# A change to a kernel

A Trainium2 kernel in raw Bass. Each change is traced through the code before it is run; then its result is given, and at the end why.

## The inputs

From the reference program:

~~~python
kernel_name = 'mk_conv_seq_d2_conv_nchw64_r4_22c021'
~~~

The reference program's inputs, by name, type and shape:

~~~text
x: float32 [8, 16, 64, 64]
L0_conv_ln_w: float32 [16]
L0_conv_ln_b: float32 [16]
L0_conv_dw_w: float32 [16, 1, 3, 3]
L0_conv_dw_b: float32 [16]
L0_conv_eca_w1: float32 [1, 1, 3]
L0_conv_eca_w2: float32 [1, 1, 3]
L0_conv_eca_w3: float32 [1, 1, 3]
L0_conv_eca_wc: float32 [1, 3, 3]
L0_conv_wq: float32 [16, 16]
L0_conv_wk: float32 [16, 16]
L0_conv_wv: float32 [16, 16]
L0_conv_down_w: float32 [8, 1, 2, 2]
L0_conv_down_b: float32 [8]
L0_conv_sa_w: float32 [1, 16]
L0_conv_sa_b: float32 [1]
L0_conv_po_w: float32 [16, 16]
L0_conv_po_b: float32 [16]
L1_conv_w_off: float32 [27, 16, 3, 3]
L1_conv_b_off: float32 [27]
L1_conv_w: float32 [16, 16, 3, 3]
L1_conv_b: float32 [16]
L1_conv_gamma: float32 [16]
L1_conv_beta: float32 [16]
~~~

## The kernel

This version passes the check below. Parts that the changes do not touch are left out, as marked.

~~~python
from contextlib import ExitStack
import numpy as np
import concourse.bass as bass
from concourse import mybir
F32 = mybir.dt.float32
BF16 = mybir.dt.bfloat16
ALU = mybir.AluOpType
ACT = mybir.ActivationFunctionType
AX = mybir.AxisListType
B, C, H, W = 8, 16, 64, 64
HW = H * W
P = B * C
# ... lines 13 to 17 left out
HE = H + SHIFT
K1 = WS * WS
K2 = (WS // 2) ** 2
CH = 512
NCH = HW // CH
RPC = CH // W
KK = 9
OC = 3 * KK
PAIRS = B // 2
BR = 4
NR = 2 * BR + 1
TOP = BR + 1
# ... lines 30 to 42 stand in the diff
    for name, n in spec:
        out[name] = (at, at + n)
        at += n
    return out, at
WCOL, NWC = _columns(_WCOLS)
RCOL, NRC = _columns(_RCOLS)
CCOL, NCC = _columns(_CCOLS)
def constants():
    c = np.zeros((P, NCC), np.float32)
    def put(name, a):
        c[:a.shape[0], CCOL[name][0]:CCOL[name][1]] = a.reshape(a.shape[0], -1)
    p = np.arange(P)
    bm = (p[:, None] // C == np.arange(B)).astype(np.float32)
    put("ident", np.eye(P, dtype=np.float32))
    put("bmask", bm)
    put("h0", bm * (p[:, None] % C < CS))
    put("h1", bm * (p[:, None] % C >= CS))
    put("ec", (p[:, None] % C == np.arange(C)).astype(np.float32))
# ... lines 61 to 68 stand in the diff
    put("xg", isx[:, None] * (np.arange(CH) % W)[None].astype(np.float32))
    put("jrel", np.tile(np.arange(NR) - float(BR), (P, 1)))
# ... lines 71 to 84 stand in the diff
        def sb(name, shape, dt=F32):
# ... lines 86 to 92 stand in the diff
        cst = sb("cst", [P, NCC])
        bcol = sb("bcol", [PAIRS * OC, 1])
        xp = sb("xp", [P, (H + 2) * (W + 2)])
# ... lines 96 to 102 stand in the diff
        flag = sb("flag", [1, 1], mybir.dt.int32)
        def cutter(name, n):
            region, at = sb(name, [P, n]), [0]
            def cut(k):
                if k is None:
                    at[0] = 0
                    return None
                at[0] += k
                assert at[0] <= n, (name, at[0], n)
                return region[:, at[0] - k:at[0]]
            return cut
        cut = cutter("region", 27680)
        xe = cut(HE * HE)
        qw = cut(HW)
        kw = cut(HW)
        vw = cut(HW)
        kv = cut(NWR * NWR * 2 * K2)
        x1 = cut(HW)
        ye = cut(HE * HE)
# ... lines 122 to 129 stand in the diff
        kb = cut2(2 * 2 * B * K1).rearrange("p (u w k) -> p u w k", u=2, w=2)
        kvb = cut2(2 * 2 * 2 * B * K2).rearrange("p (u w t k) -> p u w t k", u=2, w=2, t=2)
        ee = cut2(2 * B * (K1 + K2)).rearrange("p (u k) -> p u k", u=2)
        pts = cut2(2 * 5 * P).rearrange("p (u t k) -> p u t k", u=2, t=5)
        v0 = cut2(2 * 2 * P).rearrange("p (u w a b c) -> p u w a b c", u=2, w=2, a=4, b=2)
        v1 = cut2(2 * 2 * P).rearrange("p (u w k) -> p u w k", u=2, w=2)
        qs = cut2(2 * 2 * K1).rearrange("p (u w k) -> p u w k", u=2, w=2)
        vs = cut2(2 * 2 * 2 * K1).rearrange("p (u w d k) -> p u w d k", u=2, w=2, d=2)
        on = cut2(2 * P).rearrange("p (u k) -> p u k", u=2)
        sm = cut2(2 * 3 * 2 * B).rearrange("p (u t k) -> p u t k", u=2, t=3)
# ... lines 140 to 147 stand in the diff
        PS = ctx.enter_context(nc.psum_tensor("PS", [P, 8, 512], F32))
        def w_(name):
            return wr[:, WCOL[name][0]:WCOL[name][1]]
        def r_(name):
            return rp[:, RCOL[name][0]:RCOL[name][1]]
        def c_(name, parts=P):
            return cst[0:parts, CCOL[name][0]:CCOL[name][1]]
# ... lines 155 to 157 left out
        xe3, ye3, x13, xp3 = grid(xe, HE), grid(ye, HE), grid(x1, W), grid(xp[:, :], W + 2)
        x03 = grid(x0, W)
        img4 = img.rearrange("p (r k o) -> p r k o", k=KK, o=C)
        os4 = osam.rearrange("p (r g o) -> p r g o", g=PAIRS, o=C)
        aw4 = aw.rearrange("p (r k j) -> p r k j", k=KK, j=NR)
        mk4 = mk.rearrange("p (r g k) -> p r g k", g=PAIRS, k=KK)
        py4 = py.rearrange("p (r g k) -> p r g k", g=PAIRS, k=KK)
        kv4 = kv.rearrange("p (w t k) -> p w t k", t=2, k=K2)
        def mid(ap, n):
            return ap.unsqueeze(1).to_broadcast([ap.shape[0], n, ap.shape[1]])
        def end(ap, n):
            return ap.unsqueeze(len(ap.shape)).to_broadcast(list(ap.shape) + [n])
        def done(n, per=1):
            return (n + 3) * per
        def free(n, per=1):
            return (n + 1) * per
        x_in, w_in = sem("x_in"), sem("w_in")
        bd_ready, pads_ready = sem("bd_ready"), sem("pads_ready")
# ... lines 176 to 179 left out
        down_step, conv_step, eca_step = sem("down_step"), sem("conv_step"), sem("eca_step")
        eca_sum, eca_pre, eca_gate, eca_back = sem("eca_sum"), sem("eca_pre"), sem("eca_gate"), sem("eca_back")
        staged, s_ready, vt_ready, max_ready = sem("staged"), sem("s_ready"), sem("vt_ready"), sem("max_ready")
        sub_ready, exp_ready, sum_ready, rcp_ready = sem("sub_ready"), sem("exp_ready"), sem("sum_ready"), sem("rcp_ready")
        vt_out, pt_ready, pt_out, o_ready = sem("vt_out"), sem("pt_ready"), sem("pt_out"), sem("o_ready")
        on_ready, ot_ready, ye_out, yext_ready = sem("on_ready"), sem("ot_ready"), sem("ye_out"), sem("yext_ready")
# ... lines 186 to 196 stand in the diff
        u_ready, os_ready = sem("u_ready"), sem("os_ready")
        off_max, off_row, off_step, flag_ready = sem("off_max"), sem("off_row"), sem("off_step"), sem("flag_ready")
        abs_ready, part_ready = sem("abs_ready"), sem("part_ready")
# ... lines 200 to 217 stand in the diff
        def _(sp):
            sp.dma_start(x0, x.rearrange("b c h w -> (b c) (h w)")).then_inc(x_in, 16)
            for b in range(B):
                sp.dma_start(wr[C * b:C * (b + 1), :], wpack).then_inc(w_in, 16)
            sp.dma_start(rp[:, :], rpack.to_broadcast([P, NRC])).then_inc(w_in, 16)
# ... lines 223 to 248 stand in the diff
                             z[:, bass.ds(n * 1024, 1024)]).then_inc(stored, 16)
            sp.wait_ge(stored, 64)
        @block.gpsimd
        def _(pool):
            pool.memset(v0, 0.0).then_inc(pads_ready, 1)
            pool.memset(xp[:, :], 0.0).then_inc(pads_ready, 1)
# ... lines 255 to 263 left out
            with pool.Fori(0, 32 // 2) as step:
                i = step * 2
                for u in range(2):
# ... lines 267 to 271 left out
                    pool.tensor_tensor(
                        kb[:, u].rearrange("p w (b k) -> p w b k", b=B),
                        kw[:, bass.ds(n * 2 * K1, 2 * K1)].rearrange("p (w k) -> p w k", w=2).unsqueeze(2).to_broadcast([P, 2, B, K1]),
                        mid(c_("h0"), 2).unsqueeze(3).to_broadcast([P, 2, B, K1]), ALU.mult).then_inc(staged, 1)
                    pool.tensor_tensor(
                        kvb[:, u].rearrange("p w t (b k) -> p (w t) b k", b=B),
                        kv[:, bass.ds(n * 4 * K2, 4 * K2)].rearrange("p (w k) -> p w k", w=4).unsqueeze(2).to_broadcast([P, 4, B, K2]),
                        mid(c_("h1"), 4).unsqueeze(3).to_broadcast([P, 4, B, K2]), ALU.mult).then_inc(staged, 1)
            pool.wait_ge(ye_out, done(31))
# ... lines 281 to 352 stand in the diff
            v.tensor_scalar(bd[:, MEAN, :].rearrange("p (b c) -> p b c", b=B), end(bm, C), 1.0 / C, None, ALU.mult).then_inc(bd_ready, 1)
            for slot, name in ((WQ, "wq"), (WK, "wk"), (WV, "wv"), (PO, "po")):
                v.tensor_tensor(bd[:, slot, :].rearrange("p (b c) -> p b c", b=B), mid(w_(name), B), end(bm, C), ALU.mult).then_inc(bd_ready, 1)
            v.tensor_scalar(bd[:, SA, :].rearrange("p (b c) -> p b c", b=B), end(bm, C), w_("sa"), None, ALU.mult).then_inc(bd_ready, 1)
            for h in range(2):
                v.tensor_tensor(
                    woff[:, h].rearrange("p t (b k) -> p t b k", b=PAIRS),
# ... lines 360 to 366 stand in the diff
            with dve.Fori(0, NCH // 2) as step:
                i = step * 2
                for u in range(2):
                    n = i + u
                    rows = xe3[:, bass.ds(n * RPC, RPC), 0:W]
                    dve.wait_ge(mu_ready, done(n))
# ... lines 373 to 389 left out
            for tap in range(4):
                for t, src in enumerate((kw, vw)):
                    o = kv4[:, :, t, :].rearrange("p w (r s) -> p w r s", r=4)
                    s4 = src.rearrange("p (w r a s b) -> p a b w r s", r=4, a=2, s=4, b=2)[:, tap // 2, tap % 2]
                    if tap == 0:
                        ins = v.tensor_scalar(o, s4, w_("down")[:, 0:1], w_("down_b") if t == 0 else 0.0, ALU.mult, ALU.add)
                    else:
                        dve.wait_ge(down_step, 2 * tap - 1 + t)
                        ins = v.scalar_tensor_tensor(o, s4, w_("down")[:, tap:tap + 1], o, ALU.mult, ALU.add)
                    ins.then_inc(down_step, 1)
            taps = [(0, 0)] + [(dy, dx) for dy in (-1, 0, 1) for dx in (-1, 0, 1) if (dy, dx) != (0, 0)]
            for n, (dy, dx) in enumerate(taps):
                wcol = w_("dw")[:, 3 * (dy + 1) + dx + 1:3 * (dy + 1) + dx + 2]
                if n == 0:
                    ins = v.tensor_scalar(x13, xe3[:, 0:H, 0:W], wcol, w_("dw_b"), ALU.mult, ALU.add)
                else:
                    ra, rb, ca, cb = max(0, -dy), H - max(0, dy), max(0, -dx), W - max(0, dx)
                    dve.wait_ge(conv_step, n)
                    ins = v.scalar_tensor_tensor(x13[:, ra:rb, ca:cb], xe3[:, ra + dy:rb + dy, ca + dx:cb + dx], wcol,
# ... lines 409 to 418 left out
            for t in range(3):
                for j, d in enumerate((1, 2, 4)):
# ... lines 421 to 423 left out
                    if t == 0:
                        ins = v.tensor_scalar(zz, src, wc, None, ALU.mult)
# ... lines 426 to 494 left out
            with dve.Fori(0, NCH // 2) as step:
# ... lines 496 to 500 left out
                for u in range(2):
                    n = i + u
                    dve.wait_ge(po_ready, done(n))
                    v.scalar_tensor_tensor(xp3[:, bass.ds(n * RPC + 1, RPC), 1:1 + W], grid(PS[:, 2 + u, :], W), w_("po_b"),
                                           x03[:, bass.ds(n * RPC, RPC), :], ALU.add, ALU.add).then_inc(xl_ready, 1)
            with dve.Fori(0, NCH // 2) as step:
                i = step * 2
                for u in range(2):
# ... lines 509 to 524 stand in the diff
                    dve.wait_ge(aw_ready, p * NCH + NCH + LAST)
                    for r in range(RPC):
# ... lines 527 to 556 stand in the diff
                                ALU.add).then_inc(abs_ready, 1)
                with dve.Fori(0, PAIRS) as g:
                    with dve.Fori(0, NBLK) as band:
                        interpolate(g * NBLK + band, g, band)
                dve.wait_ge(os_ready, done(NBLK * PAIRS * H - 1))
            with dve.Fori(0, NCH // 2) as step:
# ... lines 563 to 577 left out
            with dve.Fori(0, 4) as n:
                dve.wait_ge(f_ready, n + 1)
                zc = z[:, bass.ds(n * 1024, 1024)]
                v.tensor_tensor(grid(zc, W), grid(zc, W), xp3[:, bass.ds(n * 16 + 1, 16), 1:1 + W], ALU.add).then_inc(r_ready, 1)
        @block.scalar
# ... lines 583 to 589 stand in the diff
                for u in range(2):
                    n = i + u
                    act.wait_ge(bd_ready, 11)
                    act.wait_ge(xc_ready, done(n))
                    act.wait_ge(var_ready, free(n))
# ... lines 595 to 647 left out
            with act.Fori(0, NCH // 2) as step:
                i = step * 2
                for u in range(2):
                    n = i + u
                    act.wait_ge(gate_ready, done(n))
                    act.wait_ge(tt_ready, free(n))
                    a.activation(two[:, u, CH:], PS[:, u, :], ACT.Sigmoid, bias=r_("sa_b")).then_inc(sg_ready, 1)
            with act.Fori(0, NCH // 2) as step:
# ... lines 656 to 661 stand in the diff
                                     PS[:, 4 + 2 * u + q, 0:4 * PAIRS * OC].rearrange("p (r g k) -> p r g k", r=4, k=OC)[:, :, :, 0:KK],
                                     ACT.Copy).then_inc(py_out, 1)
# ... lines 664 to 670 stand in the diff
                act.wait_ge(t_ready, free(n))
                act.wait_ge(ab_ready, done(n, 2))
# ... lines 673 to 702 stand in the diff
                    n = i + u
                    act.wait_ge(ot2_ready, done(n))
                    a.activation(z[:, bass.ds(n * CH, CH)], PS[:, u, :], ACT.Identity, bias=w_("b"),
                                 accum_out=small[:, bass.ds(n + 8, 1)]).then_inc(z_ready, 1)
            act.wait_ge(z_ready, done(NCH - 1))
# ... lines 708 to 716 left out
        def _(pe):
            def mm(o, l, r, start=True, stop=True):
                return nc.tensor.matmul(o, l, r, start=start, stop=stop)
# ... lines 720 to 750 left out
            def scores(n, u):
                pe.wait_ge(staged, done(n, 4))
                pe.wait_ge(sub_ready, 2 * n + 4)
                for w in range(2):
                    mm(PS[64 * w:64 * (w + 1), u, :], qs[:, u, w, :], kb[:, u, w, :])
                    ins = mm(PS[64 * w:64 * (w + 1), 2, 0:P], qs[:, u, w, :], kvb[:, u, w, 0, :])
# ... lines 757 to 762 left out
            def attend(n, u):
# ... lines 764 to 771 left out
                for w in range(2):
# ... lines 773 to 776 left out
                    ins = mm(PS[part, 3, P:2 * P], pts[:, u, 4, part], v1[:, u, w, :])
# ... lines 778 to 817 left out
            with pe.Fori(0, NCH // 2) as step:
                i = step * 2
                for u in range(2):
                    n = i + u
                    pe.wait_ge(om_out, free(n, 2))
                    for h in range(2):
                        for t in range(KK):
                            ins = mm(PS[0:PAIRS * OC, 2 * h + u, :], woff[:, h, t, :],
                                     xp3[:, bass.ds(n * RPC + t // 3, RPC), t % 3:t % 3 + W], start=t == 0, stop=t == KK - 1)
                        ins.then_inc(om_ready, 1)
                    pe.wait_ge(om_out, done(n, 2))
                    pe.wait_ge(py_out, free(n, 2))
                    pe.wait_ge(mk_out, free(n, 2))
                    for r in range(RPC):
                        for h in range(2):
# ... lines 833 to 843 stand in the diff
                pe.wait_ge(u_ready, free(n))
                for k in range(KK):
                    ins = mm(PS[:, 3 * u + k // 3, 144 * (k % 3):144 * (k % 3 + 1)], wt[:, u, k, :],
                             img4[:, bass.ds(y + k // 3 if band is None else band * NR + TOP, NR), k, :])
                ins.then_inc(t_ready, 1)
            pe.wait_ge(py_out, done(NCH - 1, 2))
# ... lines 850 to 868 stand in the diff
                    for r in range(RPC):
                        px(p * H + y0 + r + 1, y0 + r + 1)
                        taps(p * H + y0 + r, y0 + r, r % 2, band)
                for r in range(RPC):
                    y = H - RPC + r
# ... lines 874 to 880 stand in the diff
                    n = i + u
                    pe.wait_ge(ob_ready, done(n))
                    pe.wait_ge(z_ready, free(n))
                    for r in range(RPC):
                        for h in range(2):
                            ins = mm(PS[64 * h:64 * (h + 1), u, W * r:W * (r + 1)], two[:, u, 64 * r:64 * (r + 1)], ident[:, 64 * h:64 * (h + 1)])
# ... lines 887 to 891 left out
def kernel(**inputs):
# ... lines 893 to 906 left out
    rows = {"w1": a[L0 + "eca_w1"], "w2": a[L0 + "eca_w2"], "w3": a[L0 + "eca_w3"], "wc": a[L0 + "eca_wc"], "sa_b": a[L0 + "sa_b"]}
    consts, sel = constants()
# ... lines 909 to 921 left out
~~~

## The check

Each version is built for the chip and then run in the instruction-level simulator with its race detector on. The run must end, and the outputs must be finite and agree with the reference within bounds. A version can fail by a data race, a semaphore race, a deadlock, NaN or inf, wrong values, a read of memory that it has not written, or a refusal by the build. The simulator fills memory that was never written with NaN and refuses most reads of bytes that still belong to an earlier tile.

## Change 1, to the kernel above

~~~diff
--- before.py
+++ after.py
@@ -30,13 +30,14 @@
 NBLK = -(-H // NR)
 IR = TOP + NBLK * NR
 LN_EPS, BN_EPS = 1e-6, 1e-5
-SP3 = 32
+FOLD = 27
+AHEAD = NCH
 _WCOLS = [("wq", C), ("wk", C), ("wv", C), ("po", C), ("sa", 1), ("woff", KK * OC), ("w", KK * C),
           ("ln_w", 1), ("ln_b", 1), ("dw_b", 1), ("po_b", 1), ("dw", KK), ("down", 4), ("down_b", 1),
           ("b", 1), ("gamma", 1), ("beta", 1)]
 _RCOLS = [("w1", 3), ("w2", 3), ("w3", 3), ("wc", 9), ("sa_b", 1)]
 _CCOLS = [("ident", P), ("eps_ln", 1), ("eps_bn", 1), ("bmask", B), ("h0", B), ("h1", B), ("ec", C), ("bmt", P), ("osum", P),
-          ("negx", 1), ("m1", 1), ("m2", 1), ("kxadd", 1), ("xg", CH), ("jrel", NR),
+          ("negx", 1), ("kxadd", 1), ("xg", CH), ("jrel", NR),
           ("jabs", NBLK * NR), ("yabs", H * KK)]
 def _columns(spec):
     at, out = 0, {}
@@ -61,8 +62,6 @@
     put("bmt", bm.T)
     put("osum", (p[:, None] % C == p[None] % C).astype(np.float32))
     put("negx", -(p[:, None] % W).astype(np.float32))
-    put("m1", (p[:96, None] >= SP3).astype(np.float32))
-    put("m2", (p[:96, None] >= 2 * SP3).astype(np.float32))
     ch = np.arange(PAIRS * OC) % OC
     isx = (ch >= KK) & (ch < 2 * KK)
     put("kxadd", (isx * (ch % 3 - 1.0))[:, None].astype(np.float32))
@@ -71,14 +70,14 @@
     put("jabs", np.tile(np.arange(NBLK * NR) * 1.0, (P, 1)))
     y, k = np.meshgrid(np.arange(H), np.arange(KK), indexing="ij")
     put("yabs", np.tile((y + k // 3 - 1.0).reshape(1, -1), (P, 1)))
-    sel = np.zeros((96, KK, 2, W), np.float32)
+    sel = np.zeros((2, 3, KK, KK, 2, W), np.float32)
     for s in range(3):
         for h in range(2):
             for k in range(KK):
-                sel[s * SP3 + h * KK + k, k, h] = 1.0
+                sel[h, s, k, k, h] = 1.0
     put("eps_ln", np.full((P, 1), LN_EPS))
     put("eps_bn", np.full((P, 1), BN_EPS))
-    return c, sel.reshape(96, -1)
+    return c, sel.reshape(2 * 3 * KK, -1)
 def build(nc, x, wpack, rpack, boff, consts, selc, out):
     ctx = ExitStack()
     with ctx:
@@ -86,7 +85,7 @@
             return ctx.enter_context(nc.sbuf_tensor(name, shape, dt))
         def sem(name):
             return ctx.enter_context(nc.semaphore(name))
-        om_dram = nc.dram_tensor("om_scratch", (B * OC, HW), F32, kind="Internal").ap()
+        px_dram = nc.dram_tensor("px_scratch", (B, 3, KK, HW), BF16, kind="Internal").ap()
         x0t = sb("x0", [P, HW])
         wr = sb("wr", [P, NWC])
         rp = sb("rp", [P, NRC])
@@ -96,7 +95,7 @@
         bd = sb("bd", [P, 6, P])
         MEAN, WQ, WK, WV, PO, SA = range(6)
         woff = sb("woff", [P, 2, KK, PAIRS * OC])
-        selb = sb("selb", [96, KK, P], BF16)
+        selb = sb("selb", [2 * 3 * KK, KK, P], BF16)
         two = sb("two", [P, 2, 2 * CH])
         small = sb("small", [P, 64])
         ecab = sb("ecab", [B, 128])
@@ -122,8 +121,8 @@
         cut(None)
         img = cut(IR * KK * C)
         osam = cut(H * PAIRS * C)
-        st = cut(HW)
-        z = st
+        z = cut(HW)
+        sx = z[:, 0:HW // 2].bitcast(BF16)[0:2 * 3 * KK, :]
         aw = cut(H * KK * NR)
         mk = cut(H * PAIRS * KK)
         cut2 = cutter("region2", 7776)
@@ -140,8 +139,8 @@
         cut2(None)
         wt = cut2(2 * KK * P).rearrange("p (u k s) -> p u k s", u=2, k=KK)
         uu = cut2(2 * KK * NR * C).rearrange("p (u a o) -> p u a o", u=2, o=C)
-        sx = cut2(HW // 2).bitcast(BF16)
-        tmpb = cut2(HW // 8).bitcast(BF16)
+        spl = osam[:, 0:3 * 2 * CH].bitcast(BF16).rearrange("p (u s k) -> p u s k", u=2, s=3)
+        rest = osam[0:PAIRS * OC, 3 * 2 * CH:4 * 2 * CH]
         py = x0t[:, 0:H * PAIRS * KK]
         ab = x0t[:, H * PAIRS * KK:H * PAIRS * KK + 2 * KK * W].rearrange("p (u k) -> p u k", u=2)
         x0 = x0t[:, :]
@@ -186,11 +185,13 @@
         yc_ready, gate_ready, sg_ready, gx_ready = sem("yc_ready"), sem("gate_ready"), sem("sg_ready"), sem("gx_ready")
         tt_ready, po_ready, xl_ready = sem("tt_ready"), sem("po_ready"), sem("xl_ready")
         om_ready, om_out, tr_ready, py_out, mk_out = sem("om_ready"), sem("om_out"), sem("tr_ready"), sem("py_out"), sem("mk_out")
-        om_done = sem("om_done")
-        om_stored = [sem("om_stored0"), sem("om_stored1")]
+        hi_ready, rest_ready, mid_ready, lo_ready = sem("hi_ready"), sem("rest_ready"), sem("mid_ready"), sem("lo_ready")
+        px_done = sem("px_done")
+        px_stored = [sem("px_stored0"), sem("px_stored1")]
         zeros_ready = sem("zeros_ready")
         pool_turn = sem("pool_turn")
-        ox_in, ox_step, px_ready = sem("ox_in"), sem("ox_step"), sem("px_ready")
+        act_turn = sem("act_turn")
+        px_in, row_out, fold_ready = sem("px_in"), sem("row_out"), sem("fold_ready")
         is_ready, im_ready, im_out = sem("is_ready"), sem("im_ready"), sem("im_out")
         ad_ready, aa_ready, ar_ready, aw_ready = sem("ad_ready"), sem("aa_ready"), sem("ar_ready"), sem("aw_ready")
         bc_ready, ab_ready, wt_ready, t_ready = sem("bc_ready"), sem("ab_ready"), sem("wt_ready"), sem("t_ready")
@@ -200,18 +201,27 @@
         ob_ready, ot2_ready, z_ready, bn_step = sem("ob_ready"), sem("ot2_ready"), sem("z_ready"), sem("bn_step")
         bn_sum, bn_mean, bn_sq, bn_var, bn_std, bn_aff = [sem("bn_" + n) for n in "sum mean sq var std aff".split()]
         f_ready, r_ready, stored = sem("f_ready"), sem("r_ready"), sem("stored")
-        def branches(eng, passes):
+        def branches(eng, streams, passes):
             eng.wait_ge(flag_ready, 1)
             large = eng.value_load(flag[0:1, 0:1], min_val=0, max_val=1)
             with eng.If(large == 0):
-                with eng.Fori(0, PAIRS) as g:
-                    passes(g, g, None)
+                streams()
                 eng.nop()
             with eng.Else():
                 with eng.Fori(0, PAIRS) as g:
                     with eng.Fori(0, NBLK) as band:
                         passes(g * NBLK + band, g, band)
                 eng.nop()
+        def stream(eng, pair):
+            def chunks(f):
+                f(0, 0)
+                with eng.Fori(0, (NCH - 2) // 2) as i:
+                    f(2 * i + 1, 1)
+                    f(2 * i + 2, 0)
+                f(NCH - 1, 1)
+            with eng.Fori(0, PAIRS - 1) as g:
+                pair(g, False, chunks)
+            pair(PAIRS - 1, True, chunks)
         block = ctx.enter_context(nc.Block())
         LAST = 2
         @block.sync
@@ -223,26 +233,36 @@
             sp.dma_start(cst[:, :], consts).then_inc(w_in, 16)
             for b in range(PAIRS):
                 sp.dma_start(bcol[OC * b:OC * (b + 1), :], boff).then_inc(w_in, 16)
-            sp.dma_start(two[0:96, :, :].rearrange("p a b -> p (a b)")[:, 0:KK * P], selc).then_inc(w_in, 16)
-            sp.sem_inc(om_done, 2)
+            sp.dma_start(two[0:2 * 3 * KK, :, :].rearrange("p a b -> p (a b)")[:, 0:KK * P], selc).then_inc(w_in, 16)
+            sp.sem_inc(px_done, 2)
             with sp.Fori(0, NCH // 2) as step:
                 i = step * 2
                 for u in range(2):
                     n = i + u
-                    sp.wait_ge(om_out, done(n, 2))
-                    for h in range(2):
-                        sp.dma_start(om_dram[h * PAIRS * OC:(h + 1) * PAIRS * OC, bass.ds(n * CH, CH)],
-                                     two[0:PAIRS * OC, u, h * CH:(h + 1) * CH]).then_inc(om_stored[u], 16)
-                    sp.wait_ge(om_stored[u], 16 * i + 32)
-                    sp.sem_inc(om_done, 1)
-            sp.wait_ge(zeros_ready, 1)
-            def load_px(p, g, band):
-                sp.wait_ge(ox_step, 20 * p + 20)
-                for s in range(3):
-                    for h in range(2):
-                        sp.dma_start(st[SP3 * s + KK * h:SP3 * s + KK * (h + 1), :],
-                                     om_dram[bass.ds(g * OC + h * PAIRS * OC + KK, KK), :]).then_inc(ox_in, 16)
-            branches(sp, load_px)
+                    sp.wait_ge(lo_ready, done(n))
+                    for b in range(B):
+                        row, h = OC * (b % PAIRS) + KK, b // PAIRS
+                        sp.dma_start(px_dram[b, :, :, bass.ds(n * CH, CH)].rearrange("s k c -> k s c"),
+                                     spl[row:row + KK, u, :, h * CH:(h + 1) * CH]).then_inc(px_stored[u], 16)
+                    sp.wait_ge(px_stored[u], 16 * B * (step + 1))
+                    sp.sem_inc(px_done, 1)
+            def load_px(g, first, n):
+                for h in range(2):
+                    sp.dma_start(sx[3 * KK * h:3 * KK * (h + 1), bass.ds(first, n)],
+                                 px_dram[bass.ds(g + h * PAIRS, 1), :, :, bass.ds(first, n)].rearrange("b s k c -> (b s k) c")).then_inc(px_in, 16)
+            def all_px():
+                with sp.Fori(0, NCH) as c:
+                    load_px(0, c * CH, CH)
+                def next_px(g):
+                    with sp.Fori(0, NCH) as c:
+                        sp.wait_ge(bc_ready, done(g * H + c * RPC + RPC - 1))
+                        load_px(g + 1, c * CH, CH)
+                with sp.Fori(0, PAIRS - 1) as g:
+                    next_px(g)
+            def pass_px(p, g, band):
+                sp.wait_ge(bc_ready, p * H + LAST)
+                load_px(g, 0, HW)
+            branches(sp, all_px, pass_px)
             with sp.Fori(0, 4) as n:
                 sp.wait_ge(r_ready, n + 1)
                 sp.dma_start(out.rearrange("b c h w -> (b c) (h w)")[:, bass.ds(n * 1024, 1024)],
@@ -281,72 +301,97 @@
             pool.tensor_copy(ye3[:, 0:SHIFT, SHIFT:HE], ye3[:, H:HE, SHIFT:HE]).then_inc(yext_ready, 1)
             pool.wait_ge(yext_ready, 1)
             pool.tensor_copy(ye3[:, 0:H, 0:SHIFT], ye3[:, 0:H, W:HE]).then_inc(yext_ready, 1)
-            pool.wait_ge(xl_ready, done(NCH - 1))
-            pool.memset(st[0:96, :], 0.0).then_inc(zeros_ready, 1)
+            pool.sem_inc(rest_ready, 2)
+            with pool.Fori(0, NCH // 2) as step:
+                i = step * 2
+                for u in range(2):
+                    n = i + u
+                    pool.wait_ge(hi_ready, done(n))
+                    pool.wait_ge(lo_ready, n + 2)
+                    pool.sem_inc(pool_turn, 1)
+                    pool.tensor_tensor(rest, two[0:PAIRS * OC, u, :], spl[0:PAIRS * OC, u, 0, :], ALU.subtract).then_inc(rest_ready, 1)
             pool.memset(img, 0.0).then_inc(zeros_ready, 1)
             pool.memset(wt, 0.0).then_inc(zeros_ready, 1)
             pool.sem_inc(is_ready, 4)
             pool.sem_inc(ad_ready, 2)
             pool.sem_inc(aw_ready, 2)
-            pool.sem_inc(ox_step, 20)
-            pool.wait_ge(om_done, done(NCH - 1))
+            pool.sem_inc(fold_ready, 2)
+            pool.wait_ge(tr_ready, done(NCH - 1))
             pool.wait_ge(py_out, done(NCH - 1, 2))
             pool.wait_ge(mk_out, done(NCH - 1, 2))
+            def stage(g, yc, u, h):
+                pool.tensor_tensor(
+                    two[:, u, :].rearrange("p (r h c) -> p r h c", h=2, c=W)[:, :, h, :],
+                    xp3[:, bass.ds(RPC * yc + 1, RPC), 1:1 + W],
+                    c_("bmask")[:, bass.ds(g + h * PAIRS, 1)].unsqueeze(2).to_broadcast([P, RPC, W]),
+                    ALU.mult).then_inc(is_ready, 1)
+            def difference(g, yc, rows_of_band):
+                rows = bass.ds(RPC * yc, RPC)
+                pool.tensor_tensor(
+                    aw4[:, rows],
+                    py4[:, rows, bass.ds(g, 1), :].rearrange("p r g k -> p (r g) k").unsqueeze(3).to_broadcast([P, RPC, KK, NR]),
+                    mid(rows_of_band, RPC).unsqueeze(2).to_broadcast([P, RPC, KK, NR]), ALU.subtract).then_inc(ad_ready, 1)
+            def modulate(n, g, yc):
+                rows = bass.ds(RPC * yc, RPC)
+                pool.wait_ge(ar_ready, done(n))
+                pool.sem_inc(pool_turn, 1)
+                pool.tensor_tensor(
+                    aw4[:, rows], aw4[:, rows],
+                    mk4[:, rows, bass.ds(g, 1), :].rearrange("p r g k -> p (r g) k").unsqueeze(3).to_broadcast([P, RPC, KK, NR]),
+                    ALU.mult).then_inc(aw_ready, 1)
+            def tables_ahead():
+                pool.wait_ge(zeros_ready, 2)
+                with pool.Fori(0, NCH // 2) as step:
+                    for u in range(2):
+                        yc = step * 2 + u
+                        pool.wait_ge(im_ready, free(yc))
+                        pool.sem_inc(pool_turn, 1)
+                        for h in range(2):
+                            stage(0, yc, u, h)
+                difference(0, 0, c_("jrel"))
+                modulate(0, 0, 0)
+                def pair(g, last, chunks):
+                    def chunk(c, u, end=False):
+                        s = g * NCH + c
+                        for r in range(RPC):
+                            pool.wait_ge(u_ready, done(s * RPC + r))
+                            pool.sem_inc(pool_turn, 1)
+                            pool.tensor_tensor(uu[:, r % 2, FOLD:2 * FOLD, :], uu[:, r % 2, FOLD:2 * FOLD, :],
+                                               uu[:, r % 2, 0:FOLD, :], ALU.add).then_inc(fold_ready, 1)
+                            if r == 0 and not last:
+                                pool.wait_ge(bc_ready, done(s * RPC))
+                                pool.sem_inc(pool_turn, 1)
+                            if r < 2 and not last:
+                                stage(g + 1, c, u, r)
+                            nxt = (g + 1, 0) if end else (g, c + 1)
+                            if r == 2 and not (last and end):
+                                difference(*nxt, c_("jrel"))
+                            if r == 6 and not (last and end):
+                                modulate(s + 1, *nxt)
+                    chunks(lambda c, u: chunk(c, u, isinstance(c, int) and c == NCH - 1))
+                stream(pool, pair)
             def tables(p, g, band):
+                pool.wait_ge(zeros_ready, 2)
                 for yc in range(NCH):
-                    n, u = p * NCH + yc, yc % 2
-                    pool.wait_ge(im_ready, free(n))
+                    pool.wait_ge(im_ready, free(p * NCH + yc))
                     pool.sem_inc(pool_turn, 1)
                     for h in range(2):
-                        pool.tensor_tensor(
-                            two[:, u, :].rearrange("p (r h c) -> p r h c", h=2, c=W)[:, :, h, :],
-                            xp3[:, 1 + RPC * yc:1 + RPC * (yc + 1), 1:1 + W],
-                            c_("bmask")[:, bass.ds(g + h * PAIRS, 1)].unsqueeze(2).to_broadcast([P, RPC, W]),
-                            ALU.mult).then_inc(is_ready, 1)
-                pool.wait_ge(ox_in, 96 * p + 96)
-                pool.wait_ge(bc_ready, p * H + LAST)
-                pool.sem_inc(pool_turn, 1)
-                for q in range(4):
-                    part = st[0:96, q * 1024:(q + 1) * 1024]
-                    for j in range(5):
-                        if j == 0 or j == 2:
-                            ins = pool.tensor_scalar(tmpb[0:96, :], part, c_("m1" if j == 0 else "m2", 96), None, ALU.mult)
-                        elif j == 1 or j == 3:
-                            ins = pool.tensor_tensor(part, part, tmpb[0:96, :], ALU.subtract)
-                        else:
-                            ins = pool.tensor_copy(sx[0:96, q * 1024:(q + 1) * 1024], part)
-                        ins.then_inc(ox_step, 1)
-                        pool.wait_ge(ox_step, 20 * p + 20 + 5 * q + j + 1)
-                        pool.sem_inc(pool_turn, 1)
-                grid_rows = c_("jrel") if band is None else c_("jabs")[:, bass.ds(band * NR, NR)]
-                if band is not None:
-                    pool.wait_ge(abs_ready, 1)
+                        stage(g, yc, yc % 2, h)
+                pool.wait_ge(abs_ready, 1)
                 pool.wait_ge(u_ready, p * H + LAST)
                 pool.sem_inc(pool_turn, 1)
                 for yc in range(NCH):
-                    n = p * NCH + yc
-                    rows = slice(RPC * yc, RPC * (yc + 1))
-                    pool.tensor_tensor(
-                        aw4[:, rows],
-                        py4[:, rows, bass.ds(g, 1), :].rearrange("p r g k -> p (r g) k").unsqueeze(3).to_broadcast([P, RPC, KK, NR]),
-                        mid(grid_rows, RPC).unsqueeze(2).to_broadcast([P, RPC, KK, NR]), ALU.subtract).then_inc(ad_ready, 1)
+                    difference(g, yc, c_("jabs")[:, bass.ds(band * NR, NR)])
                 for yc in range(NCH):
-                    n = p * NCH + yc
-                    rows = slice(RPC * yc, RPC * (yc + 1))
-                    pool.wait_ge(ar_ready, done(n))
-                    pool.sem_inc(pool_turn, 1)
-                    pool.tensor_tensor(
-                        aw4[:, rows], aw4[:, rows],
-                        mk4[:, rows, bass.ds(g, 1), :].rearrange("p r g k -> p (r g) k").unsqueeze(3).to_broadcast([P, RPC, KK, NR]),
-                        ALU.mult).then_inc(aw_ready, 1)
-            branches(pool, tables)
+                    modulate(p * NCH + yc, g, yc)
+            branches(pool, tables_ahead, tables)
         @block.vector
         def _(dve):
             v = nc.vector
             for s, n in ((xc_ready, 2), (rstd_ready, 2), (xn_ready, 2), (ln_ready, 2), (k_out, 2),
                          (max_ready, 4), (sub_ready, 4), (sum_ready, 4), (rcp_ready, 2), (on_ready, 4),
                          (yc_ready, 2), (gx_ready, 2), (tt_ready, 2), (xl_ready, 2), (om_out, 4),
-                         (u_ready, 2), (os_ready, 2), (ob_ready, 2)):
+                         (mid_ready, 2), (lo_ready, 2), (u_ready, 2), (os_ready, 2), (ob_ready, 2)):
                 dve.sem_inc(s, n)
             dve.wait_ge(w_in, 240)
             bm = c_("bmask")
@@ -360,7 +405,7 @@
                     w_("woff").rearrange("p (t k) -> p t k", k=OC).unsqueeze(2).to_broadcast([P, KK, PAIRS, OC]),
                     mid(bm[:, PAIRS * h:PAIRS * (h + 1)], KK).unsqueeze(3).to_broadcast([P, KK, PAIRS, OC]),
                     ALU.mult).then_inc(bd_ready, 1)
-            v.tensor_copy(selb[:, :, :].rearrange("p k m -> p (k m)"), two[0:96, :, :].rearrange("p a b -> p (a b)")[:, 0:KK * P]).then_inc(bd_ready, 1)
+            v.tensor_copy(selb[:, :, :].rearrange("p k m -> p (k m)"), two[0:2 * 3 * KK, :, :].rearrange("p a b -> p (a b)")[:, 0:KK * P]).then_inc(bd_ready, 1)
             v.tensor_scalar(bcol[:, :], bcol[:, :], c_("kxadd", PAIRS * OC), None, ALU.add).then_inc(bd_ready, 1)
             v.memset(ecab[:, :], 0.0).then_inc(bd_ready, 1)
             dve.wait_ge(bd_ready, 11)
@@ -509,16 +554,43 @@
                     n = i + u
                     dve.wait_ge(om_ready, done(n, 2))
                     dve.wait_ge(tr_ready, free(n))
-                    dve.wait_ge(om_done, free(n))
+                    dve.wait_ge(rest_ready, free(n))
                     for h in range(2):
                         v.scalar_tensor_tensor(two[0:PAIRS * OC, u, h * CH:(h + 1) * CH], PS[0:PAIRS * OC, 2 * h + u, :],
                                                bcol[:, :], c_("xg", PAIRS * OC), ALU.add, ALU.add).then_inc(om_out, 1)
+                    dve.wait_ge(rest_ready, done(n))
+                    v.tensor_copy(spl[0:PAIRS * OC, u, 1, :], rest).then_inc(mid_ready, 1)
+                    dve.wait_ge(mid_ready, done(n))
+                    v.tensor_tensor(spl[0:PAIRS * OC, u, 2, :], rest, spl[0:PAIRS * OC, u, 1, :], ALU.subtract).then_inc(lo_ready, 1)
             dve.wait_ge(py_out, done(NCH - 1, 2))
             v.tensor_reduce(small[:, 10:11], py, AX.X, ALU.max, apply_absolute_value=True).then_inc(off_max, 1)
             dve.wait_ge(off_row, 1)
             v.reduce_max(small[0:1, 11:12], PS[0:1, 3, 0:P], axis=AX.X).then_inc(off_step, 1)
             dve.wait_ge(off_step, 1)
             v.tensor_scalar(flag[:, :], small[0:1, 11:12], float(BR), None, ALU.is_gt).then_inc(flag_ready, 1)
+            def products(n, y, u):
+                dve.wait_ge(t_ready, done(n))
+                v.tensor_tensor(
+                    uu[:, u].rearrange("p (b a) o -> p b a o", b=3), PS[:, 3 * u:3 * u + 3, 0:432].rearrange("p b (a o) -> p b a o", o=C),
+                    aw4[:, bass.ds(y, 1), :, :].rearrange("p y (b k) j -> p (y b) (k j)", b=3).unsqueeze(3).to_broadcast([P, 3, 3 * NR, C]),
+                    ALU.mult).then_inc(u_ready, 1)
+            def total(y, g):
+                return os4[:, bass.ds(y, 1), bass.ds(g, 1), :].rearrange("p y g o -> p (y g o)")
+            def interpolate_all():
+                def pair(g, last, chunks):
+                    def add(n, y, u):
+                        dve.wait_ge(fold_ready, done(n))
+                        v.tensor_reduce(total(y, g), uu[:, u, FOLD:, :].rearrange("p a o -> p o a"), AX.X, ALU.add).then_inc(os_ready, 1)
+                    def chunk(c, u):
+                        s = g * NCH + c
+                        dve.wait_ge(aw_ready, done(s))
+                        for r in range(RPC):
+                            products(s * RPC + r, c * RPC + r, r % 2)
+                            if r > 0 or not isinstance(c, int) or c > 0:
+                                add(s * RPC + r - 1, c * RPC + r - 1, (r - 1) % 2)
+                    chunks(chunk)
+                    add(g * H + H - 1, H - 1, 1)
+                stream(dve, pair)
             def interpolate(p, g, band):
                 with dve.Fori(0, H // RPC) as step:
                     y0 = step * RPC
@@ -527,30 +599,19 @@
                         u = r % 2
                         y = y0 + r
                         n = p * H + y
-                        dve.wait_ge(t_ready, done(n))
-                        for b in range(3):
-                            ins = v.tensor_tensor(
-                                uu[:, u, 27 * b:27 * (b + 1), :], PS[:, 3 * u + b, 0:432].rearrange("p (a o) -> p a o", o=C),
-                                aw4[:, bass.ds(y, 1), 3 * b:3 * b + 3, :].rearrange("p y k j -> p (y k j)").unsqueeze(2).to_broadcast([P, 27, C]),
-                                ALU.mult)
-                        ins.then_inc(u_ready, 1)
+                        products(n, y, u)
                         dve.wait_ge(u_ready, done(n))
-                        total = os4[:, bass.ds(y, 1), bass.ds(g, 1), :].rearrange("p y g o -> p (y g o)")
-                        if band is None:
-                            v.tensor_reduce(total, uu[:, u].rearrange("p a o -> p o a"), AX.X, ALU.add).then_inc(os_ready, 1)
-                        else:
-                            dve.wait_ge(os_ready, n + LAST)
-                            v.tensor_reduce(small[:, 16:32], uu[:, u].rearrange("p a o -> p o a"), AX.X, ALU.add).then_inc(part_ready, 1)
-                            dve.wait_ge(part_ready, n + 1)
-                            v.tensor_tensor(total, total, small[:, 16:32], ALU.add).then_inc(os_ready, 1)
+                        dve.wait_ge(os_ready, n + LAST)
+                        v.tensor_reduce(small[:, 16:32], uu[:, u].rearrange("p a o -> p o a"), AX.X, ALU.add).then_inc(part_ready, 1)
+                        dve.wait_ge(part_ready, n + 1)
+                        v.tensor_tensor(total(y, g), total(y, g), small[:, 16:32], ALU.add).then_inc(os_ready, 1)
             dve.wait_ge(flag_ready, 1)
             large = dve.value_load(flag[0:1, 0:1], min_val=0, max_val=1)
             with dve.If(large == 0):
-                with dve.Fori(0, PAIRS) as g:
-                    interpolate(g, g, None)
+                interpolate_all()
                 dve.wait_ge(os_ready, done(PAIRS * H - 1))
             with dve.Else():
-                dve.wait_ge(zeros_ready, 3)
+                dve.wait_ge(px_done, done(NCH - 1))
                 v.memset(osam, 0.0).then_inc(off_step, 1)
                 dve.wait_ge(off_step, 2)
                 v.tensor_tensor(py4, py4, c_("yabs").rearrange("p (r k) -> p r k", k=KK).unsqueeze(2).to_broadcast([P, H, PAIRS, KK]),
@@ -583,7 +644,7 @@
         def _(act):
             a = nc.scalar
             for s, n in ((sq_ready, 2), (std_ready, 2), (q_out, 2), (v_out, 2), (exp_ready, 2), (vt_out, 6), (pt_out, 4),
-                         (ye_out, 2), (sg_ready, 2), (mk_out, 4), (py_out, 4), (im_out, 6), (ab_ready, 4), (wt_ready, 4), (aa_ready, 2), (ar_ready, 2), (z_ready, 2)):
+                         (ye_out, 2), (sg_ready, 2), (hi_ready, 2), (row_out, 2), (mk_out, 4), (py_out, 4), (im_out, 6), (ab_ready, 4), (wt_ready, 4), (aa_ready, 2), (ar_ready, 2), (z_ready, 2)):
                 act.sem_inc(s, n)
             with act.Fori(0, NCH // 2) as step:
                 i = step * 2
@@ -656,6 +717,9 @@
                 i = step * 2
                 for u in range(2):
                     n = i + u
+                    act.wait_ge(om_out, done(n, 2))
+                    act.wait_ge(px_done, free(n))
+                    a.activation(spl[0:PAIRS * OC, u, 0, :], two[0:PAIRS * OC, u, :], ACT.Copy).then_inc(hi_ready, 1)
                     act.wait_ge(tr_ready, done(n))
                     for q in range(2):
                         a.activation(py4[:, bass.ds(n * RPC + 4 * q, 4)],
@@ -664,7 +728,7 @@
                         a.activation(mk4[:, bass.ds(n * RPC + 4 * q, 4)],
                                      PS[:, 4 + 2 * u + q, 0:4 * PAIRS * OC].rearrange("p (r g k) -> p r g k", r=4, k=OC)[:, :, :, 2 * KK:3 * KK],
                                      ACT.Sigmoid).then_inc(mk_out, 1)
-            def row(n, y, u):
+            def row(n, u, slot=None):
                 act.wait_ge(bc_ready, done(n))
                 a.activation(ab[:, u, 0:320], PS[:, 6, 0:320], ACT.Abs, bias=c_("negx")).then_inc(ab_ready, 1)
                 a.activation(ab[:, u, 320:576], PS[:, 7, 0:256], ACT.Abs, bias=c_("negx")).then_inc(ab_ready, 1)
@@ -673,30 +737,54 @@
                 for h in range(2):
                     a.activation(wt[W * h:W * (h + 1), u, :, W * h:W * (h + 1)],
                                  ab[W * h:W * (h + 1), u, :].rearrange("p (k c) -> p k c", k=KK), ACT.Relu, bias=1.0, scale=-1.0).then_inc(wt_ready, 1)
-            act.wait_ge(zeros_ready, 3)
+                    if slot is None or h == 1:
+                        continue
+                    a.activation(img4[:, bass.ds(slot, 1)].rearrange("p r k o -> p (r k o)"), PS[:, 7, 256:400], ACT.Copy).then_inc(row_out, 1)
+            def image_chunk(n, yc, u):
+                act.wait_ge(im_ready, done(n))
+                act.sem_inc(act_turn, 1)
+                for b, k in enumerate((3, 3, 2)):
+                    a.activation(img4[:, bass.ds(RPC * yc + TOP + 3 * b, k)], PS[:, 4 * u + b, 0:144 * k].rearrange("p (r k o) -> p r k o", k=KK, o=C),
+                                 ACT.Copy).then_inc(im_out, 1)
+            def hat(n, yc, stage):
+                rows = aw4[:, bass.ds(RPC * yc, RPC)].rearrange("p r k j -> p (r k j)")
+                act.wait_ge((ad_ready, aa_ready)[stage], done(n))
+                act.sem_inc(act_turn, 1)
+                if stage == 0:
+                    a.activation(rows, rows, ACT.Abs).then_inc(aa_ready, 1)
+                else:
+                    a.activation(rows, rows, ACT.Relu, bias=1.0, scale=-1.0).then_inc(ar_ready, 1)
+            def weights_ahead():
+                act.wait_ge(zeros_ready, 2)
+                with act.Fori(0, (NCH - 2) // 2) as step:
+                    for u in range(2):
+                        image_chunk(step * 2 + u, step * 2 + u, u)
+                image_chunk(NCH - 2, NCH - 2, 0)
+                hat(0, 0, 0)
+                hat(0, 0, 1)
+                def pair(g, last, chunks):
+                    def chunk(c, u):
+                        s = g * NCH + c
+                        first, end = (isinstance(c, int) and c == e for e in (0, NCH - 1))
+                        for r in range(RPC):
+                            slot = TOP + H - RPC + r if first else None if last else c * RPC + (TOP - RPC + r)
+                            row(s * RPC + r, r % 2, slot)
+                            if r in (3, 5) and not (last and end):
+                                hat(s + 1, 0 if end else c + 1, (r - 3) // 2)
+                    chunks(chunk)
+                stream(act, pair)
             def weights(p, g, band):
+                act.wait_ge(zeros_ready, 2)
                 act.wait_ge(t_ready, p * H + LAST)
                 for yc in range(NCH):
-                    n, u = p * NCH + yc, yc % 2
-                    act.wait_ge(im_ready, done(n))
-                    for b, k in enumerate((3, 3, 2)):
-                        r = TOP + RPC * yc + 3 * b
-                        a.activation(img4[:, r:r + k], PS[:, 4 * u + b, 0:144 * k].rearrange("p (r k o) -> p r k o", k=KK, o=C), ACT.Copy).then_inc(im_out, 1)
-                for yc in range(NCH):
-                    n = p * NCH + yc
-                    rows = aw4[:, RPC * yc:RPC * (yc + 1)].rearrange("p r k j -> p (r k j)")
-                    act.wait_ge(ad_ready, done(n))
-                    a.activation(rows, rows, ACT.Abs).then_inc(aa_ready, 1)
-                for yc in range(NCH):
-                    n = p * NCH + yc
-                    rows = aw4[:, RPC * yc:RPC * (yc + 1)].rearrange("p r k j -> p (r k j)")
-                    act.wait_ge(aa_ready, done(n))
-                    a.activation(rows, rows, ACT.Relu, bias=1.0, scale=-1.0).then_inc(ar_ready, 1)
+                    image_chunk(p * NCH + yc, yc, yc % 2)
+                for stage in range(2):
+                    for yc in range(NCH):
+                        hat(p * NCH + yc, yc, stage)
                 with act.Fori(0, H // RPC) as step:
-                    y0 = step * RPC
                     for r in range(RPC):
-                        row(p * H + y0 + r, y0 + r, r % 2)
-            branches(act, weights)
+                        row(p * H + step * RPC + r, r % 2)
+            branches(act, weights_ahead, weights)
             with act.Fori(0, NCH // 2) as step:
                 i = step * 2
                 for u in range(2):
@@ -833,11 +921,23 @@
                             ins = mm(PS[64 * h:64 * (h + 1), 4 + 2 * u + r // 4, (r % 4) * PAIRS * OC:(r % 4 + 1) * PAIRS * OC],
                                      two[0:PAIRS * OC, u, h * CH + r * W:h * CH + (r + 1) * W], ident[0:PAIRS * OC, 0:PAIRS * OC])
                     ins.then_inc(tr_ready, 1)
-            def px(n, y):
+            def image_row(bank, at, u, r):
+                return mm(PS[:, bank, at:at + KK * C], two[:, u, P * r:P * (r + 1)], w_("w"))
+            def image_chunk(n, u):
+                pe.wait_ge(is_ready, done(n, 2))
+                pe.wait_ge(im_out, free(n, 3))
+                for r in range(RPC):
+                    ins = image_row(4 * u + r // 3, 144 * (r % 3), u, r)
+                ins.then_inc(im_ready, 1)
+            def px(n, y, image=None, before=False):
                 pe.wait_ge(ab_ready, 2 * n + 4)
+                if before:
+                    pe.wait_ge(row_out, n + 2)
+                if image is not None:
+                    image_row(7, 256, *image)
                 for k in range(KK):
                     o = PS[:, 6, W * k:W * (k + 1)] if k < 5 else PS[:, 7, W * (k - 5):W * (k - 4)]
-                    ins = mm(o, selb[:, k, :], sx[0:96, bass.ds(y * W, W)])
+                    ins = mm(o, selb[:, k, :], sx[:, bass.ds(y * W, W)])
                 ins.then_inc(bc_ready, 1)
             def taps(n, y, u, band):
                 pe.wait_ge(wt_ready, done(n, 2))
@@ -850,19 +950,39 @@
             pe.wait_ge(mk_out, done(NCH - 1, 2))
             pe.wait_ge(off_max, 1)
             mm(PS[0:1, 3, 0:P], small[:, 10:11], ident).then_inc(off_row, 1)
+            def sample_all():
+                with pe.Fori(0, (NCH - 2) // 2) as step:
+                    for u in range(2):
+                        image_chunk(step * 2 + u, u)
+                image_chunk(NCH - 2, 0)
+                pe.wait_ge(im_out, done(NCH - 2, 3))
+                pe.wait_ge(is_ready, done(NCH - 1, 2))
+                pe.wait_ge(px_in, 32)
+                px(0, 0, image=(1, 0))
+                def pair(g, last, chunks):
+                    def chunk(c, u):
+                        s = g * NCH + c
+                        first, end = (isinstance(c, int) and c == e for e in (0, NCH - 1))
+                        here = first or not last
+                        for r in range(RPC):
+                            n = s * RPC + r
+                            if r < RPC - 1:
+                                px(n + 1, c * RPC + r + 1, (1 - u, r + 1) if here else None, here)
+                            elif not (last and end):
+                                pe.wait_ge(px_in, 32 * s + 64)
+                                if not last:
+                                    pe.wait_ge(is_ready, done(s + AHEAD, 2))
+                                px(n + 1, 0 if end else (c + 1) * RPC, (u, 0) if not last else None, here)
+                            taps(n, c * RPC + r, r % 2, None)
+                    chunks(chunk)
+                stream(pe, pair)
             def sample(p, g, band):
                 pe.wait_ge(u_ready, p * H + LAST)
                 pe.wait_ge(ab_ready, 2 * (p * H + LAST))
                 for yc in range(NCH):
-                    n, u = p * NCH + yc, yc % 2
-                    pe.wait_ge(is_ready, done(n, 2))
-                    pe.wait_ge(im_out, free(n, 3))
-                    for r in range(RPC):
-                        ins = mm(PS[:, 4 * u + r // 3, 144 * (r % 3):144 * (r % 3 + 1)],
-                                 two[:, u, P * r:P * (r + 1)], w_("w"))
-                    ins.then_inc(im_ready, 1)
+                    image_chunk(p * NCH + yc, yc % 2)
                 pe.wait_ge(im_out, (p * NCH + NCH + LAST) * 3)
-                pe.wait_ge(ox_step, 20 * p + 40)
+                pe.wait_ge(px_in, 32 * p + 32)
                 px(p * H, 0)
                 with pe.Fori(0, (H - RPC) // RPC) as step:
                     y0 = step * RPC
@@ -874,7 +994,7 @@
                     if r < RPC - 1:
                         px(p * H + y + 1, y + 1)
                     taps(p * H + y, y, r % 2, band)
-            branches(pe, sample)
+            branches(pe, sample_all, sample)
             with pe.Fori(0, NCH // 2) as step:
                 i = step * 2
                 for u in range(2):
~~~

### Trace

1. The diff in order:
 - Constants: `SP3`, `m1` and `m2` go, `FOLD` and `AHEAD` come. `sel` gets 54 rows in (h, s, k) order.
 - DRAM: `om_dram` becomes bf16 `px_dram`.
 - SBUF: `selb` has 54 rows, `z` takes `st`'s place, `sx` is a view of `z`, and `spl` and `rest` are views of `osam`.
 - Semaphores: `hi/rest/mid/lo_ready`, `px_done`, `px_stored`, `act_turn`, `px_in`, `row_out`, `fold_ready`.
 - `branches` takes a streaming arm, with the new `stream`.
 - SP: stores of the split, then per-chunk loads (`all_px`) or per-pass loads.
 - Pool: `rest`, staging, `difference`, `modulate`, fold.
 - DVE: mid and lo, `products`, `interpolate_all`.
 - ACT: hi copy, `row` with an image slot, `hat`.
 - PE: `image_row` in bank 7 at 256:400, `px`, `sample_all`.

2. Space. `img` is 77*144 = 11088 floats and `osam` runs 11088..15184. `z` ends at 19280, `aw` at 24464, and `mk` at 26768 of 27680. `spl` takes 3072 floats of `osam` (6144 bf16 = 2*3*1024), and `rest` takes the last 1024. `wt` and `uu` take 4896 of 7776. Everything fits.

3. Does the split overwrite live data? `spl` lies over old `kw`/`vw`. The first `hi` waits for `om_out`, behind `om_ready` and the finished `xp`, so attention is over. For n=0 `hi` needs `px_done` 1 (it starts at 2). For n=2 it needs 3, one finished store. `rest` waits for `hi_ready` n+3 and `lo_ready` n+2, so lo of n-1 has left the single `rest` buffer. DVE rewrites `two[u]` only at `rest_ready` n+1, which is `rest` of n-2 finished. These hold at n=0, 7 and 15.

4. Stores. Eight DMAs per chunk give 128 on `px_stored[u]`, and SP waits for `16 * B * (step + 1)`: 128 at step 0, 1024 at step 7. Each parity has its own semaphore, and SP waits for the full count before it issues the next chunk. Those waits cannot be met early.

5. Row order. The store writes (s, k, c) for image b, and the load flattens `(b s k)` into `sx` rows 27h..27h+26. `sel[h, s, k, k, h]` flattens to the same order, so the selection sums hi, mid and lo of the right half.

6. Initial images. PE makes chunks 0..6. Pool's stage for yc=7 waits for `im_ready` 8, which is chunk 5 read out of `two[1]`. PE waits for `im_out` and for `is_ready` of chunk 7 before `px(0, 0, image=(1, 0))`. Banks 4..6 have been read by then.

7. Does streaming overwrite image slots that taps still read? In chunk 1, row y=8+r writes slot 5+r = y-3, and taps at y' read slots y'..y'+10. `row` waits for `t_ready` at free(n), so taps up to y-2 are finished. At a pair boundary, row 0 writes slot 61 while taps for y=63 may still run; they read 63..73. Row 2 writes slot 63, after y=63 has finished. No overlap.

8. Bank 7. `px(n)` waits for `ab_ready` 2n+4 and, where images flow, `row_out` n+2. At the last pair, chunk 0 ends with `before=True`, so the eighth image copy is covered; later no copies occur. Each matmul there is a complete group, so clearing bits between them loses nothing.

9. Staging and tables. Stage (g+1, c) waits for `bc_ready` of px s*8; px s*8-1 was the last reader of that `two` half. PE waits for `is_ready` at index s+8, which is that stage. ACT's `hat(s+1)` after rows 3 and 5 waits for Pool's difference at r=2, which needs only u of row 2. Modulate at r=6 follows `ar_ready`. No cycle appears. Fold adds rows 0..26 into 27..53, and the reduce takes 27..80: all 81 terms once.

10. Chunked loads, SP: `with sp.Fori(0, NCH) as c: load_px(0, c * CH, CH)` issues 8*2 = 16 DMAs with no wait between them, every one `.then_inc(px_in, 16)`. The total for pair 0 is 256. Overwriting is safe in later pairs, since `next_px` waits for `bc_ready` of the chunk's last px.

11. Can PE's wait be met by other loads? PE executes `pe.wait_ge(px_in, 32)` and then reads `sx[:, 0:64]`, written by both halves of chunk 0. Up to 16 DMAs are in flight on that one semaphore. If chunk 0 h=0 and chunk 1 h=0 finish first, `px_in` is 32 while rows 27..53 of chunk 0 are still landing. The Trainium skill (DMA: Bandwidth & Descriptors) states that DMAs on one queue are not ordered in completion, and that two in flight on one semaphore can fill each other's count. Nothing else orders chunk 0 h=1 before that matmul.

12. Later trips. For s=0, PE waits for `px_in` 96 - 32 = 64, again a partial count out of 256; for s=3 it waits for 160. Only s=6 in pair 0 asks for 256, the full total if no later load has been issued; but `next_px` may have issued chunk 0 of pair 1 by then, so even that can be met by other increments. For `pass_px` by contrast PE waits for 32p+32 with one pass in flight, which is exact.

13. The old code waited for `ox_in` 96p+96, the whole of what was in flight. The new partial waits are therefore the only ordering in the change that rests on DMA completion order. All other handshakes traced close. The race exists at the first load on every input taking the small-offset arm, and the natural report is a wait on `px_in` that different increments can meet; the same gap also leaves the `sx` read unordered. The forecast is a semaphore race at `px_in`. A checker treating one queue's completions as ordered would let it through.

Verdict before the run: it fails with a semaphore race (chance of passing: 32 in 100).

### Result

The version failed with a semaphore race.

~~~text
SemaphoreRace: PE (I-6001) waits for semaphore $162 px_in >= 32, which can be met by SP (I-201) (incremented it to 16), SP (I-212) (incremented it to 32) and also by SP (I-201) (incremented it to 240), SP (I-212) (incremented it to 256): on hardware the wait may pass after either.
~~~

## Trying a fix

Step 11 found this: PE's `px_in` wait of 32 is met by I-201's 16 and I-212's 32, but also by their increments of a later trip, up to 240 and 256. SP must see each chunk's full count before issuing the next one, in `next_px` too.

~~~diff
--- before.py
+++ after.py
@@ -254,8 +254,10 @@
                 with sp.Fori(0, NCH) as c:
                     load_px(0, c * CH, CH)
+                    sp.wait_ge(px_in, 32 * c + 32)
                 def next_px(g):
                     with sp.Fori(0, NCH) as c:
                         sp.wait_ge(bc_ready, done(g * H + c * RPC + RPC - 1))
                         load_px(g + 1, c * CH, CH)
+                        sp.wait_ge(px_in, 32 * (g * NCH + c) + 32 * NCH + 32)
                 with sp.Fori(0, PAIRS - 1) as g:
                     next_px(g)
~~~

Only one chunk's two DMAs are then in flight, so 32 * (index + 1) means that chunk and all before it have landed; the later increments are ordered after the counted ones. The new counts run 32 to 256 for pair 0 and 288 to 1024 after it, matching PE's `32 * s + 64`. SP waits only for its own DMAs, so no cycle arises. The remaining risk is a second fault that stopping at the first wait hid. Chance of passing: 85 in 100.

The patched version failed with a data race.

~~~text
RaceCondition: Single-core race (core 0)
WRITE(region2) without proper synchronization with prior op READ(region2) which is DVE instruction #450, but this WRITE is only synchronized with DVE instructions through #448.
Prior Instruction I-1901 : DVE TensorReduce out=[dt.float32@region_set:R[DVE_tmp_1908][[27680, 128], [1, 16]]] in=[dt.float32@region2_set+2736:[[7776, 128], [1, 16], [16, 54]]] op=AluOpType.add axis=AxisListType.X  update:S[os_ready]++1
Current Instruction I-1913 : DVE TensorTensor wait:S[t_ready]>=R[DVE_tmp_1910] out=[dt.float32@region2_set+2304:[[7776, 128], [1, 1296]]] in=[dt.float32@PS_set:[[4096, 128], [512, 3], [1, 432]], dt.float32@region_set+19442:[[27680, 128], [1, 81], [0, 16]]] op=AluOpType.mult  update:S[u_ready]++1
~~~

### A second try, on top of the first

The `px_in` race is gone; the fault now shown was hidden behind it. The write at region2 offset 2304 is `products` on `uu[:, 0]`. Its `aw` operand starts at 19442, which is 19280 + 2*81, so y is 2. The prior read at 2736, past 27*16 words, is `add` of row 0. DVE issues products 0, products 1, add 0, products 2. `t_ready` of row 2 covers only products 0, #448, through PE's `u_ready` wait of `free(n)`; add 0 is #450. The old loop waited for `u_ready` of the row before; the delayed `add` in `interpolate_all` lost that order. A repair can wait for add n-2: `os_ready` starts at 2 and stands at n+1 after it, which is `free(n)`. Placed in `products`, it covers every row of both arms.

~~~diff
--- before.py
+++ after.py
@@ -572,4 +572,5 @@
             v.tensor_scalar(flag[:, :], small[0:1, 11:12], float(BR), None, ALU.is_gt).then_inc(flag_ready, 1)
             def products(n, y, u):
+                dve.wait_ge(os_ready, free(n))
                 dve.wait_ge(t_ready, done(n))
                 v.tensor_tensor(
~~~

Before products n, adds 0 to n-2 have been issued at every row, over chunk and pair boundaries too, so `os_ready` reaches n+1 and no deadlock arises; rows 0 and 1 pass on the initial 2. The banded arm also gives one increment a row. The add itself waited for the fold of n-2, so Pool's accesses are ordered as well. Risk remains in other same-engine reuse behind this race, though `ab`, `wt` and `aw` are ordered through other engines. Chance of passing: 82 in 100.

The patched version passed the check.

The pass bears out both waits: one chunk's loads in flight in the streaming arm, and `add` n-2 finished before `products` n. The first hunk ran alone; the second was never run without it, and the patched version was not run on a chip. This is a cure. It gives up overlap between chunk loads. The first try's "SP must see each chunk's full count before issuing the next one" is too strict: a separate semaphore for each chunk in flight would also tell the chunks apart (not run). In the banded arm the new wait is redundant: `dve.wait_ge(os_ready, n + LAST)` of the row before already covers it.

## Why change 1 failed

For the loads, the deciding rule is in the Trainium skill (DMA: Bandwidth & Descriptors): loads in flight on one semaphore fill each other's count. It adds that an HWDGE load on k engines posts 16 − k at once. With 27 destination partitions k is below 16, so 32 can come before the data. A chip could therefore multiply stale `sx` bytes (not run). A later increment is harmless once it is ordered after the wait or after the increments that the wait counted. SP's wait after each chunk supplies the second of these.

The second fault is a write after a read on one engine. The check does not take DVE's issue order as proof that an earlier read has finished; a semaphore wait or an explicit drain has to cover that read. A wait that covers the product of a row does not cover the later reduce of that row. Before the change, each product's own completion was waited for before its reduce, so the next product's wait also covered the reduce in front of it.

The trace in hindsight. The forecast of a semaphore race was right; steps 10 and 11 decided it. Step 13's "All other handshakes traced close" is false: step 9 followed the fold and the reduce but never asked what orders the reuse of a `uu` slot behind the delayed `add`, and the first try ran into that data race. Two steps name trips that do not exist, since `NCH` is 8. Step 3's check at n=15 is false: n ends at 7. Step 4's "1024 at step 7" is false: `sp.Fori(0, NCH // 2)` ends at step 3, where the wait is for 512. Neither slip changes a conclusion. The recount of the load counts agrees: 64 at s=0, 160 at s=3, 256 at s=6, and 96 for the six old loads. Step 3's "lies over old `kw`/`vw`" needs `SHIFT`, and step 6's reading of `im_ready` 8 needs its seed; both stand in left-out lines. The patched version passes with two `uu` slots and with the other handshakes as the change wrote them.

To carry over. When one whole-tensor load is split into chunks that a consumer takes one by one, compare each wait with everything that can be in flight on that semaphore. A wait for part of that total identifies no particular chunk. When a change delays the last read of a buffer slot, find again the wait that puts the slot's next write after that read, on the same engine too.
